# A change to a kernel

A Trainium2 kernel in raw Bass. Each change is traced through the code before it is run; then its result is given, and at the end why.

## The inputs

From the reference program:

~~~python
kernel_name = 'mk_audio_tower_d1_tok_audfeat1024_r4_acee5c'
~~~

The reference program's inputs, by name, type and shape:

~~~text
x: float32 [128, 125, 256]
L0_tok_Wv: float32 [256, 256]
L0_tok_bv: float32 [256]
L0_tok_Wo: float32 [256, 256]
L0_tok_bo: float32 [256]
L0_tok_decay_w: float32 [32]
L0_attn_log_dt: float32 [256]
L0_attn_log_A_real: float32 [256, 32]
L0_attn_A_imag: float32 [256, 32]
L0_attn_C: float32 [256, 32, 2]
L0_attn_D: float32 [256]
L0_ffn_rW1: float32 [256, 1024]
L0_ffn_rb1: float32 [1024]
L0_ffn_rW2: float32 [1024, 1024]
L0_ffn_rb2: float32 [1024]
L0_ffn_rW3: float32 [1024, 8]
L0_ffn_rb3: float32 [8]
L0_ffn_eW1: float32 [8, 256, 1024]
L0_ffn_eb1: float32 [8, 1024]
L0_ffn_eW2: float32 [8, 1024, 256]
L0_ffn_eb2: float32 [8, 256]
~~~

## The kernel

This version passes the check below. Parts that the changes do not touch are left out, as marked.

~~~python
from contextlib import ExitStack
import concourse.bass as bass
from concourse import mybir
F32 = mybir.dt.float32
F32R = mybir.dt.float32r
BF16 = mybir.dt.bfloat16
I32 = mybir.dt.int32
ALU = mybir.AluOpType
ACT = mybir.ActivationFunctionType
AX = mybir.AxisListType.X
P = 128
B, TIN, C = 128, 125, 256
T = TIN + 1
TAPS = 32
NM = 32
CC = C // P
HID = 1024
HC = HID // P
E = 8
CAP = int(T / E * 1.25)
SL = E * CAP
HSL = SL // 2
EPS = 1e-5
GB = 4
NG = B // GB
GT = GB * T
PAIRS = B // 2
# ... lines 28 to 35 stand in the diff
ROUND = 12582912.0
TWO_PI = 6.283185307179586
PI2_A = 6.28125
PI2_B = 0.0019350051879882812
PI2_C = 3.019915981956753e-07
PI_BELOW = 3.1415925
def wait(eng, sem, value):
    if isinstance(value, int) and value <= 0:
        return
    eng.wait_ge(sem, value)
def wait_apart(eng, sem, value, passed):
    wait(eng, sem, value)
    if not isinstance(value, int):
        eng.sem_inc(passed, 1)
class Chain:
    def __init__(self, eng, sem, base=0):
        self.eng, self.sem, self.base, self.n = eng, sem, base, 0
    def step(self, ins):
        ins.then_inc(self.sem, 1)
        self.n += 1
        self.eng.wait_ge(self.sem, self.base + self.n)
def split(chain, eng, hi, lo, src):
    chain.step(eng.tensor_copy(hi, src))
    chain.step(eng.tensor_tensor(lo, src, hi.bitcast(F32), ALU.subtract))
# ... lines 60 to 82 left out
def load_hankel(eng, scratch, hankel, i, s):
    n = HANKEL // HANKEL_SLOTS
    rows = bass.AP(scratch["kern"].tensor, (i * HANKEL + s * n) * LPAD, [[1, T], [LPAD, n], [1, P]])
    eng.dma_start(hankel["rows"][:, s * n:(s + 1) * n, :], rows).then_inc(hankel["loaded"][s], 16)
def phase_tokens(nc, A, scratch, xn, hankel):
    h1_dram, kern_dram, taps_dram = scratch["h1"], scratch["kern"], scratch["taps"]
    with ExitStack() as ctx:
        def sb(name, shape, dt=F32):
            return ctx.enter_context(nc.sbuf_tensor(name, shape, dt))
        def sem(name):
            return ctx.enter_context(nc.semaphore(name))
# ... lines 94 to 116 left out
        h1 = xn
        stats = sb("stats", [T, 2 * STEP, 6])
        mv = sb("mv", [T, 2 * STEP, 2])
        var = sb("var", [T, 2 * STEP])
        rstd = sb("rstd", [T, 2 * STEP])
        newton = sb("newton", [T, 2 * STEP])
        shift = sb("shift", [T, 2 * STEP])
        far_space = ExitStack()
        def far(name, shape, dt=F32):
            return far_space.enter_context(nc.sbuf_tensor(name, shape, dt, side="right"))
# ... lines 127 to 150 left out
        hankel["rows"] = hankel["space"].enter_context(nc.sbuf_tensor("rows_in", [T, HANKEL, P], F32, side="right"))
        ps_s = [ctx.enter_context(nc.psum_tensor(f"ps_s{n}", [P, 512], F32)) for n in range(STEP)]
        ps_h = [ctx.enter_context(nc.psum_tensor(f"ps_h{n}", [P, 512], F32)) for n in range(STEP)]
# ... lines 154 to 192 left out
        def _(sp):
            sp.dma_start(wo[:], A["L0_tok_Wo"].rearrange("(k p) n -> p k n", p=P)).then_inc(weights_in, 16)
            sp.dma_start(wv[:], A["L0_tok_Wv"].rearrange("(k p) n -> p k n", p=P)).then_inc(weights_in, 16)
            sp.dma_start(bo_row[:], A["L0_tok_bo"].rearrange("(a n) -> a n", a=1)).then_inc(weights_in, 16)
# ... lines 197 to 222 left out
        def _(pool):
# ... lines 224 to 292 left out
            for c in range(CC):
                last = pool.tensor_tensor(kern[:, c, 127:128], kern[:, c, 127:128], d_skip[:, c:c + 1], ALU.add)
# ... lines 295 to 298 left out
        def _(act):
# ... lines 300 to 307 left out
            act.dma_start(conv_rev[:], bass.AP(taps_dram.tensor, 0, [[1, TIN], [1, T]])).then_inc(conv_in, 16)
            act.dma_start(logs[:, 0:2], A["L0_attn_log_dt"].rearrange("(c p) -> p c", p=P),
                          allow_slow_non_contiguous=True).then_inc(modes_in, 16)
            act.dma_start(logs[:, 2:2 + CC * NM].rearrange("p (c n) -> p c n", c=CC),
                          A["L0_attn_log_A_real"].rearrange("(c p) n -> p c n", p=P)).then_inc(modes_in, 16)
            act.dma_start(a_im[:], A["L0_attn_A_imag"].rearrange("(c p) n -> p c n", p=P)).then_inc(modes_in, 16)
            act.dma_start(c_in[:], A["L0_attn_C"].rearrange("(c p) n r -> p c n r", p=P)).then_inc(modes_in, 16)
# ... lines 315 to 351 left out
        def _(dve):
# ... lines 353 to 424 left out
            def turn(i, conv=True, proj=True):
                if conv:
                    for k in range(STEP):
                        u = i * STEP + k
                        dve.wait_ge(s_hi_ready, u + 1)
                        dve.tensor_tensor(s_lo[:, k], ps_s[k][:, 0:2 * CC * T], s_hi[:, k].bitcast(F32),
                                          ALU.subtract).then_inc(s_lo_ready, 1)
                if proj:
                    for k in range(STEP):
                        v = (i - 1) * STEP + k
                        wait_apart(dve, h1_ready, v + 1, passed_dve)
                        for j in range(2):
                            b = h1[:, bass.ds(2 * v + j, 1), :].rearrange("p o c -> p (o c)")
                            dve.bn_stats(stats[:, 2 * k + j, :], b).then_inc(stats_done, 1)
                    v = (i - 1) * STEP
                    wait_apart(dve, stats_done, 2 * (v + STEP), passed_dve)
                    for n in range(2 * STEP):
                        dve.bn_aggr(mv[:, n, :], stats[:, n, :]).then_inc(aggr_done, 1)
# ... lines 443 to 456 left out
        def _(pe):
            pe.wait_ge(consts_made, 3)
            pe.wait_ge(weights_in, 80)
            for m in range(CC):
                for e in range(CC):
                    last = pe.transpose(ps_w[m][:, e * P:(e + 1) * P], wo[:, e, m * P:(m + 1) * P], ident[:])
            last.then_inc(woT_done, 1)
# ... lines 464 to 467 left out
            for d in range(CC):
                for m in range(CC):
                    last = pe.matmul(ps_w[d][:, 0:C], wv[:, m, d * P:(d + 1) * P], woT[:, m, :],
                                     start=(m == 0), stop=(m == CC - 1))
            last.then_inc(w_done, 1)
            pe.wait_ge(weights_ready, 2)
            def turn(i, conv_=True, proj=True):
                if conv_:
                    for k in range(STEP):
# ... lines 477 to 479 left out
                        for j in range(2):
                            for c in range(CC):
                                n = (j * CC + c) * T
                                last = pe.matmul(ps_s[k][:, n:n + T], x_in[:, k, j, c * P:(c + 1) * P], conv[:],
                                                 start=True, stop=True)
                        last.then_inc(conv_done, 1)
                if proj:
                    for k in range(STEP):
# ... lines 488 to 491 left out
                        for j in range(2):
                            for c in range(CC):
                                n = (j * CC + c) * T
                                last = matmul3(pe, ps_h[k][0:T, j * C:(j + 1) * C], s_hi[:, k, n:n + T],
                                               s_lo[:, k, n:n + T], w_hi[:, c, :], w_lo[:, c, :], False,
                                               j == 1 and c == CC - 1)
                        last.then_inc(proj_done, 1)
            turn(0, proj=False)
            turn(1)
            with pe.Fori(2, TURNS) as i:
                turn(i)
# ... lines 503 to 509 stand in the diff
    assert UNITS * CH == HANKEL and SLOTS == HANKEL_SLOTS
# ... lines 511 to 517 stand in the diff
        y_stored = ctx.enter_context(nc.semaphore("y_stored"))
# ... lines 519 to 529 stand in the diff
                for s in range(SLOTS):
                    wait(sp, toep_ready, (i - 1) * SLOTS + s + 1)
                    load_hankel(sp, scratch, hankel, i, s)
# ... lines 533 to 542 stand in the diff
                for s in range(SLOTS):
                    dve.wait_ge(toep_loaded[s], 16 * (i + 1))
                    wait_apart(dve, y_done, (i - 1) * UNITS + (s + 1) * LD, passed_dve)
                    h = slice(s * LD * CH, (s + 1) * LD * CH)
                    dve.tensor_copy(toep[:, h, :], rows_in[:, h, T - 1::-1]).then_inc(toep_ready, 1)
            turn(0)
            with dve.Fori(1, TURNS_B) as i:
                turn(i)
        @block.tensor
        def _(pe):
            def turn(i):
# ... lines 554 to 563 stand in the diff
            with pe.Fori(1, TURNS_B) as i:
                turn(i)
        @block.scalar
        def _(act):
            def turn(i):
# ... lines 569 to 583 stand in the diff
    MM = 4
    with ExitStack() as ctx:
        def sb(name, shape, dt=F32, side="left"):
# ... lines 587 to 610 stand in the diff
        prob = sb("prob", [T, GB, E])
        key = sb("key", [T, GB, E])
        first = sb("first", [T, GB, E])
        rest = sb("rest", [T, GB, E])
        chosen = sb("chosen", [T, GB, E])
# ... lines 616 to 625 stand in the diff
        ps_r = ctx.enter_context(nc.psum_tensor("ps_r", [P, 512], F32))
        logit_ps = ps_r[0:T, 0:GB * 2 * E].rearrange("p (b e) -> p b e", b=GB)
        pos_ps = ps_r[0:T, GB * 2 * E:GB * 3 * E]
        h1_in = sem("c_h1_in")
        y_in = sem("c_y_in")
# ... lines 631 to 664 left out
        raw2_in = [sem(f"raw2_in{k}") for k in range(HC)]
        hi_done = sem("router_hi_done")
        w1_ready = sem("w1_ready")
        w2_ready = sem("w2_ready")
        w3_ready = sem("w3_ready")
# ... lines 670 to 675 stand in the diff
        def bank_of(piece):
            n = piece % 3 * SL
            return ps_x[piece // 3][:, n:n + SL]
        def w2_low(eng, k):
            eng.wait_ge(hi_done, k + 2)
            eng.tensor_tensor(w["w2_lo"][:, k], raw["w2"][:, k], w["w2_hi"][:, k].bitcast(F32), ALU.subtract)\
               .then_inc(w2_ready, 1)
        def groups(eng, turn, before, after):
            before()
            turn(0, route=False)
            turn(1)
            with eng.Fori(2, NG - 1) as g:
# ... lines 688 to 691 left out
        def _(sp):
            def load(g):
                wait(sp, h2_ready, g)
                sp.dma_start(h1[:], h1_dram[:, bass.ds(g * GB, GB), :]).then_inc(h1_in, 16)
                sp.dma_start(y[:], y_dram[:, bass.ds(g * GB, GB), :]).then_inc(y_in, 16)
            def store_h2(g):
                wait(sp, h2_ready, g + 1)
                sp.dma_start(h2_dram[:, bass.ds(g * GB, GB), :], h2[:]).then_inc(h2_stored, 16)
            def store_rows(g):
# ... lines 701 to 714 stand in the diff
            load(2)
            def turn(g):
                store_rows(g - 1)
                store_h2(g + 1)
                load(g + 2)
# ... lines 720 to 722 left out
            store_rows(NG - 3)
            store_h2(NG - 1)
            store_rows(NG - 2)
            store_rows(NG - 1)
            sp.wait_ge(h2_stored, 16 * NG)
# ... lines 728 to 733 stand in the diff
            pool.affine_select(out=w["ident"][:], in_=w["ident"][:], compare_op=ALU.not_equal, fill=1.0, base=0,
                               pattern=[[-1, P]], channel_multiplier=1).then_inc(consts_ready, 1)
            pool.wait_ge(made, 2)
            pool.affine_select(out=w["earlier"][:], in_=w["earlier"][:], compare_op=ALU.is_gt, fill=0.0, base=0,
                               pattern=[[1, T]], channel_multiplier=-1).then_inc(consts_ready, 1)
            pool.iota(w["rank"][:], pattern=[[0, GB], [-1, E]], base=E, channel_multiplier=0,
# ... lines 740 to 746 stand in the diff
            def norm(g):
                wait(act, norm_ready, g + 1)
                wait(act, rest_ready, g)
                wait(act, xT_done, g)
                for b in range(GB):
                    act.activation(x2[:, b], h2[:, b], ACT.Identity, bias=shift[:, b:b + 1], scale=rstd[:, b:b + 1])\
                       .then_inc(norm_done, 1)
            def copy_xT(g):
                wait(act, xT_done, g + 1)
                for c in range(CC):
                    act.copy(xT_hi[:, c], ps_x[c][:, 0:GT]).then_inc(xT_hi_ready, 1)
            def relus(g, layer, tiles):
                bias = w["rb1"] if layer == 0 else w["rb2"]
                for t in tiles:
                    n = g * TILES + layer * NT + t
                    act.wait_ge(tile_done, n + 1)
                    wait(act, lo_ready, n - RELU + 1)
                    act.activation(relu[:, t % RELU], ps_m[t % MM][:, 0:GT], ACT.Relu,
                                   bias=bias[:, t:t + 1]).then_inc(relu_done, 1)
            def copy_logT(g):
                wait(act, logT_done, g + 1)
                act.copy(logT[:], ps_l[0:2 * E, 0:GT]).then_inc(logT_copied, 1)
# ... lines 769 to 771 left out
            def copy_rows(g):
                wait(act, rows_done, g + 1)
                wait(act, rows_stored, 16 * g)
                for n in range(PIECES):
                    act.copy(rows[:, n // GB, :, n % GB, :], bank_of(n).rearrange("p (e s) -> p e s", e=E))\
                       .then_inc(rows_copied, 1)
            def part0(g):
                wait(act, rows_done, g)
                wait(act, norm_done, GB * (g + 1))
                act.copy(x2_part[0][:], x2[:]).then_inc(part0_ready, 1)
            def part1(g):
# ... lines 783 to 791 stand in the diff
                relus(g, 1, [1, 2, 3])
                if route:
                    copy_rows(g - 1)
                part0(g)
                relus(g, 1, [4])
# ... lines 797 to 799 left out
                relus(g, 1, [5])
                if prep:
                    copy_xT(g + 1)
                relus(g, 1, [6, 7])
            def w2_high(chunks):
                for k in chunks:
# ... lines 806 to 818 stand in the diff
                exps(NG - 1)
                copy_rows(NG - 1)
            groups(act, turn, before, after)
        @block.vector
        def _(dve):
            def stats_of(g):
                wait(dve, h1_in, 16 * (g + 1))
                wait(dve, y_in, 16 * (g + 1))
                wait(dve, h2_stored, 16 * g)
                wait(dve, norm_done, GB * g)
                dve.tensor_tensor(h2[:], h1[:], y[:], ALU.add).then_inc(h2_ready, 1)
                wait(dve, h2_ready, g + 1)
                for b in range(GB):
                    dve.bn_stats(stats[:, b, :], h2[:, b]).then_inc(stats_done, 1)
                wait_apart(dve, stats_done, GB * (g + 1), passed_dve)
                for b in range(GB):
                    dve.bn_aggr(mv[:, b, :], stats[:, b, :]).then_inc(aggr_done, 1)
                wait(dve, aggr_done, GB * (g + 1))
                ch = Chain(dve, prep_chain, g * RSTD_STEPS)
                rstd_steps(ch, dve, mv[:, :, 1], var[:], rstd[:], newton[:])
                dve.scalar_tensor_tensor(shift[:], mv[:, :, 0], -1.0, rstd[:], ALU.mult, ALU.mult)\
                   .then_inc(norm_ready, 1)
            def split_xT(g):
                wait(dve, xT_hi_ready, CC * (g + 1))
                for c in range(CC):
                    dve.tensor_tensor(xT_lo[:, c], ps_x[c][:, 0:GT], xT_hi[:, c].bitcast(F32), ALU.subtract)\
                       .then_inc(xT_ready, 1)
            def splits(g, layer, tiles):
                hi, lo = (a1_hi, a1_lo) if layer == 0 else (a2_hi, a2_lo)
                for t in tiles:
# ... lines 849 to 852 left out
                    dve.tensor_copy(hi[:, t], relu[:, t % RELU]).then_inc(hi_ready, 1)
# ... lines 854 to 856 left out
            def rest_of_x2(g):
                wait(dve, part0_ready, g + 1)
                wait(dve, part2_ready, g)
                dve.tensor_tensor(x2_rest[:], x2[:], x2_part[0][:], ALU.subtract).then_inc(rest_ready, 1)
            def part2(g):
                wait(dve, part1_ready, g + 1)
                dve.tensor_tensor(x2_part[2][:], x2_rest[:], x2_part[1][:], ALU.subtract).then_inc(part2_ready, 1)
# ... lines 864 to 871 left out
            def choose(g):
                ch = Chain(dve, route_chain, g * ROUTE_STEPS)
                wait(dve, logit_done, g + 1)
                bias = w["rb3"][0:T, :].rearrange("p (o e) -> p o e", o=1).to_broadcast((T, GB, E))
# ... lines 876 to 878 left out
                dve.tensor_tensor(logit[:], logit[:], over_e(m1), ALU.subtract).then_inc(exp_ready, 1)
# ... lines 880 to 888 left out
                dve.tensor_tensor(gate[:, bass.ds(g * GB * E, GB * E)].rearrange("p (b e) -> p b e", b=GB),
                                  prob[:], chosen[:], ALU.mult)
                assert ch.n == ROUTE_STEPS - 1
            def slots(g):
                at = place[:, bass.ds(g * GB * E, GB * E)]
# ... lines 894 to 896 left out
                dve.tensor_tensor(at, pos_ps, key[:].rearrange("p b e -> p (b e)"), ALU.add)\
                   .then_inc(place_ready, 1)
                wait(dve, place_ready, g + 1)
                wait(dve, rows_done, g)
                dve.tensor_tensor(onehot[:], w["slot_no"][0:T],
# ... lines 902 to 908 stand in the diff
                splits(g, 1, [1])
                if prep:
                    stats_of(g + 1)
                splits(g, 1, [2])
                if route:
                    slots(g - 1)
# ... lines 915 to 921 left out
                splits(g, 1, [6, 7])
            def before():
                dve.wait_ge(hi_done, 1)
                dve.tensor_tensor(w["w1_lo"][:], raw["w1"][:], w["w1_hi"][:].bitcast(F32), ALU.subtract)\
# ... lines 926 to 938 stand in the diff
            groups(dve, turn, before, after)
        @block.tensor
        def _(pe):
            def transpose_x2(g):
# ... lines 943 to 945 left out
                for c in range(CC):
                    for b in range(GB):
                        last = pe.transpose(ps_x[c][:, b * T:(b + 1) * T], x2[:, b, c * P:(c + 1) * P],
                                            w["ident"][0:T, 0:T])
                last.then_inc(xT_done, 1)
            def layer(g, n_layer, tiles):
                w_hi, w_lo = (w["w1_hi"], w["w1_lo"]) if n_layer == 0 else (w["w2_hi"], w["w2_lo"])
                x_hi, x_lo = (xT_hi, xT_lo) if n_layer == 0 else (a1_hi, a1_lo)
                chunks = CC if n_layer == 0 else HC
                for t in tiles:
                    n = g * TILES + n_layer * NT + t
# ... lines 957 to 959 left out
                    for k in range(chunks):
                        if n_layer == 1 and t == 0:
                            wait(pe, lo_ready, g * TILES + k + 1)
                        o = slice(t * P, (t + 1) * P)
                        last = matmul3(pe, ps_m[t % MM][:, 0:GT], w_hi[:, k, o], w_lo[:, k, o], x_hi[:, k], x_lo[:, k],
                                       k == 0, k == chunks - 1)
                    last.then_inc(tile_done, 1)
            def logits(g):
                wait(pe, lo_ready, (g + 1) * TILES)
                wait(pe, rows_copied, PIECES * g)
                for k in range(HC):
                    pe.matmul(ps_l[0:2 * E, 0:GT], w["w3"][:, k, :], a2_hi[:, k], start=(k == 0), stop=False)
                    last = pe.matmul(ps_l[0:E, 0:GT], w["w3"][:, k, 0:E], a2_lo[:, k], start=False, stop=(k == HC - 1))
                last.then_inc(logT_done, 1)
            def transpose_logits(g):
                wait(pe, logT_copied, g + 1)
                wait_apart(pe, onehot_ready, g, passed_pe)
                for b in range(GB):
                    last = pe.transpose(ps_r[0:T, b * 2 * E:(b + 1) * 2 * E], logT[:, b * T:(b + 1) * T],
                                        w["ident"][0:2 * E, 0:2 * E])
                last.then_inc(logit_done, 1)
# ... lines 981 to 983 left out
            def gather(g):
                wait(pe, onehot_ready, g + 1)
                wait(pe, part2_ready, g + 1)
                for n in range(PIECES):
                    c, b = n // GB, n % GB
                    hot = onehot[:, b * E:(b + 1) * E, :].rearrange("p e s -> p (e s)")
                    for part in range(3):
                        last = pe.matmul(bank_of(n), x2_part[part][:, b, c * P:(c + 1) * P], hot, start=(part == 0),
                                         stop=(part == 2))
                last.then_inc(rows_done, 1)
            def turn(g, route=True, prep=True):
                layer(g, 0, range(NT))
                if route:
                    logits(g - 1)
                else:
                    pe.wait_ge(w2_ready, HC)
                    pe.wait_ge(w3_ready, 1)
                    pe.wait_ge(consts_ready, 4)
                layer(g, 1, [0])
                if route:
                    transpose_logits(g - 1)
                layer(g, 1, [1, 2])
                if route:
                    positions(g - 1)
                layer(g, 1, [3])
                if route:
# ... lines 1010 to 1014 left out
            def before():
                pe.wait_ge(consts_ready, 1)
# ... lines 1017 to 1024 left out
def phase_experts(nc, A, scratch, w):
    rows_dram, out_dram = scratch["rows"], scratch["slots"]
    SPT = 4
    TPE = -(-CAP // SPT)
    MM = 4
    RELU = 4
    N = SPT * B
# ... lines 1032 to 1034 left out
    with ExitStack() as ctx:
        def sb(name, shape, dt=F32):
            return ctx.enter_context(nc.sbuf_tensor(name, shape, dt))
        def sem(name):
            return ctx.enter_context(nc.semaphore(name))
        w1_raw = sb("w1_raw", [P, CC, HID])
        w2_raw = sb("w2_raw", [P, HC, C])
        w1_hi = [sb(f"d_w1_hi{n}", [P, CC, HID], F32R) for n in range(2)]
        w1_lo = [sb(f"d_w1_lo{n}", [P, CC, HID], F32R) for n in range(2)]
        w2_hi = [sb(f"d_w2_hi{n}", [P, HC, C], F32R) for n in range(2)]
        w2_lo = [sb(f"d_w2_lo{n}", [P, HC, C], F32R) for n in range(2)]
        rows = sb("d_rows", [P, CC, B * CAP])
# ... lines 1047 to 1050 left out
        relu = sb("d_relu", [P, RELU, N])
# ... lines 1052 to 1055 left out
        ps_m = [ctx.enter_context(nc.psum_tensor(f"ps_d{n}", [P, 512], F32)) for n in range(MM)]
        ps_o = [ctx.enter_context(nc.psum_tensor(f"ps_o{n}", [P, 512], F32)) for n in range(SPT)]
# ... lines 1058 to 1089 left out
        def _(sp):
# ... lines 1091 to 1096 left out
            def load_b2(e, q):
                sp.dma_start(b2[:, q], A["L0_ffn_eb2"][bass.ds(e, 1)].to_broadcast((P, C))).then_inc(b2_in[q], 16)
# ... lines 1099 to 1102 left out
            def store(e, j):
                for r in range(slots_of(j)):
                    wait(sp, out_ready, e * CAP + j * SPT + r + 1)
                    sp.dma_start(out_dram[bass.ds(e * CAP + j * SPT + r, 1)].rearrange("o b c -> b (o c)"), out[:, r])\
                      .then_inc(out_stored[r], 16)
            for c in range(CC):
                sp.dma_start(w1_raw[:, c], A["L0_ffn_eW1"][0, c * P:(c + 1) * P]).then_inc(first_in[c], 16)
            sp.dma_start(b1_rows[:], A["L0_ffn_eb1"].rearrange("e (k p) -> (e k) p", p=P)).then_inc(b1_in, 16)
            load_rows(0)
            sp.dma_start(w2_raw[:], A["L0_ffn_eW2"][0].rearrange("(k p) n -> p k n", p=P)).then_inc(first_in[CC], 16)
            def turn(i, first=False, last=False):
                for q in range(2):
                    e = 2 * i + q
                    for j in range(TPE):
                        if j == 0:
                            wait(sp, out_ready, (e - 1) * CAP)
# ... lines 1119 to 1130 left out
        def _(pool):
            def split_w(e, q):
                wait(pool, w_in, 32 * e)
                wait_apart(pool, out_done, (e - 1) * CAP, passed_pool)
                pool.tensor_copy(w1_hi[q][:], w1_raw[:]).then_inc(w_hi_done, 1)
                pool.tensor_copy(w2_hi[q][:], w2_raw[:]).then_inc(w_hi_done, 1)
                wait(pool, w_hi_done, 2 * e)
                pool.tensor_tensor(w1_lo[q][:], w1_raw[:], w1_hi[q][:].bitcast(F32), ALU.subtract).then_inc(w_ready, 1)
                pool.tensor_tensor(w2_lo[q][:], w2_raw[:], w2_hi[q][:].bitcast(F32), ALU.subtract).then_inc(w_ready, 1)
# ... lines 1140 to 1167 left out
        def _(act):
            for c in range(CC):
                act.wait_ge(first_in[c], 16)
                act.copy(w1_hi[0][:, c], w1_raw[:, c]).then_inc(first_hi, 1)
            act.wait_ge(b1_done, 1)
            act.copy(b1[:], ps_m[0][:, 0:E * HC]).then_inc(b1_ready, 1)
            act.wait_ge(rows_in, 16)
            for c in range(CC):
                act.copy(x_hi[0][:, c].rearrange("p (s b) -> p s b", s=SPT), first_tile(c)).then_inc(first_hi, 1)
            act.wait_ge(first_in[CC], 16)
            act.copy(w2_hi[0][:], w2_raw[:]).then_inc(first_hi, 1)
            act.wait_ge(b1_ready, 1)
            def turn(i, first=False, last=False):
                for q in range(2):
                    for j in range(TPE):
                        e, n = 2 * i + q, slots_of(j) * B
                        for t in range(HC):
                            m = (e * TPE + j) * HC + t
                            act.wait_ge(tile_done, m + 1)
                            wait_apart(act, lo_ready, m - RELU + 1, passed_act)
                            act.activation(relu[:, t % RELU, 0:n], ps_m[t % MM][:, 0:n], ACT.Relu,
                                           bias=b1[:, bass.ds(e * HC + t, 1)]).then_inc(relu_done, 1)
            in_turns(act, turn)
        @block.vector
        def _(dve):
            def splits(e, j, q):
                n, s = slots_of(j) * B, (q * TPE + j) % 2
                for t in range(HC):
                    m = (e * TPE + j) * HC + t
                    dve.wait_ge(relu_done, m + 1)
                    dve.tensor_copy(a_hi[s][:, t, 0:n], relu[:, t % RELU, 0:n]).then_inc(hi_ready, 1)
                    dve.wait_ge(hi_ready, m + 1)
                    dve.tensor_tensor(a_lo[s][:, t, 0:n], relu[:, t % RELU, 0:n], a_hi[s][:, t, 0:n].bitcast(F32),
                                      ALU.subtract).then_inc(lo_ready, 1)
            def add_bias(e, j, q):
                if j == 0:
                    wait(dve, b2_in[q], 16 * (e // 2 + 1) if isinstance(e, int) else 8 * (e - q) + 16)
                for r in range(slots_of(j)):
                    wait(dve, out_done, e * CAP + j * SPT + r + 1)
# ... lines 1207 to 1225 left out
            dve.tensor_tensor(w2_lo[0][:], w2_raw[:], w2_hi[0][:].bitcast(F32), ALU.subtract).then_inc(w_ready, 1)
# ... lines 1227 to 1229 left out
        def _(pe):
# ... lines 1231 to 1233 left out
            def layer1(e, j, q):
                n, s = slots_of(j) * B, (q * TPE + j) % 2
                wait(pe, x_ready, e * TPE + j + 1)
                if j == 0:
                    wait(pe, w_ready, 1 if isinstance(e, int) and e == 0 else 2 * (e + 1))
                for t in range(HC):
                    m = (e * TPE + j) * HC + t
                    wait(pe, relu_done, m - MM + 1)
                    for k in range(CC):
                        o = slice(t * P, (t + 1) * P)
                        last = matmul3(pe, ps_m[t % MM][:, 0:n], w1_hi[q][:, k, o], w1_lo[q][:, k, o],
                                       x_hi[s][:, k, 0:n], x_lo[s][:, k, 0:n], k == 0, k == CC - 1)
                    last.then_inc(tile_done, 1)
            def layer2(e, j, q):
# ... lines 1248 to 1251 left out
                for r in range(slots_of(j)):
# ... lines 1253 to 1258 left out
                    for k in range(HC):
                        last = matmul3(pe, ps_o[r][:, 0:C], a_hi[s][:, k, rows_at], a_lo[s][:, k, rows_at],
                                       w2_hi[q][:, k], w2_lo[q][:, k], k == 0, k == HC - 1)
                    last.then_inc(out_done, 1)
# ... lines 1263 to 1271 left out
def phase_combine(nc, scratch, w, place, gate, result):
    h2_dram, slots_dram = scratch["h2"], scratch["slots"]
    STEP_E = 4
    TURNS_E = NG // STEP_E
    with ExitStack() as ctx:
        def sb(name, shape, dt=F32):
            return ctx.enter_context(nc.sbuf_tensor(name, shape, dt))
        def sem(name):
            return ctx.enter_context(nc.semaphore(name))
        hot = sb("e_hot", [T, STEP_E, GB * E, CAP])
        mix = sb("e_mix", [T, STEP_E, GB * E, CAP])
        mixT = sb("e_mixT", [HSL, STEP_E, 2, GT])
        slots = sb("e_slots", [HSL, STEP_E, 2, GB * C])
        h2 = sb("e_h2", [T, STEP_E, GB, C])
        out = sb("e_out", [T, STEP_E, GB, C])
        ps_t = [[ctx.enter_context(nc.psum_tensor(f"ps_t{n}{h}", [P, 512], F32)) for h in range(2)] for n in range(2)]
        ps_c = [[ctx.enter_context(nc.psum_tensor(f"ps_c{n}{h}", [P, 512], F32)) for h in range(2)] for n in range(2)]
        slots_in = [sem(f"slots_in{n}") for n in range(STEP_E)]
# ... lines 1290 to 1297 left out
        block = ctx.enter_context(nc.Block())
        def in_turns(eng, turn):
            turn(0, mixing=False)
            turn(1)
            with eng.Fori(2, TURNS_E) as i:
                turn(i)
            turn(TURNS_E, mix=False)
        @block.sync
# ... lines 1306 to 1313 stand in the diff
            def turn(i, load_next=True):
                for k in range(STEP_E):
                    g = i * STEP_E + k
                    wait(sp, out_ready, 2 * (g + 1))
                    sp.dma_start(result[bass.ds(g * GB, GB)].rearrange("b t c -> t b c"), out[:, k])\
                      .then_inc(out_stored[k], 16)
                    if load_next:
                        load(g + STEP_E, k)
# ... lines 1322 to 1327 left out
        def _(pool):
            def turn(i):
                for k in range(STEP_E):
                    g = i * STEP_E + k
                    span = bass.ds(g * GB * E, GB * E)
                    wait(pool, mixT_done, g - STEP_E + 1)
                    over = (T, GB * E, CAP)
                    wait(pool, hot_done, g + 1)
                    pool.tensor_tensor(mix[:, k], hot[:, k],
                                       gate[:, span].rearrange("p (n o) -> p n o", o=1).to_broadcast(over),
# ... lines 1338 to 1342 left out
        def _(pe):
            def turn(i, mix=True, mixing=True):
                for k in range(STEP_E):
                    if mix:
# ... lines 1347 to 1349 left out
                        for h in range(2):
                            for b in range(GB):
                                at = mix_at(k, b, h)
                                last = pe.transpose(ps_t[k % 2][h][0:HSL, b * T:(b + 1) * T], at, w["ident"][0:T, 0:T])
                        last.then_inc(mixT_done, 1)
# ... lines 1355 to 1361 stand in the diff
                                last = pe.matmul(ps_c[k % 2][b // 2][0:T, b % 2 * C:(b % 2 + 1) * C],
                                                 mixT[:, k, h, b * T:(b + 1) * T], slots[:, k, h, b * C:(b + 1) * C],
                                                 start=(h == 0), stop=(h == 1))
                        last.then_inc(sum_done, 1)
            def mix_at(k, b, h):
# ... lines 1367 to 1369 left out
        def _(act):
            def turn(i):
                for k in range(STEP_E):
# ... lines 1373 to 1375 left out
                    for h in range(2):
                        act.copy(mixT[:, k, h], ps_t[k % 2][h][0:HSL, 0:GT]).then_inc(mixT_ready, 1)
# ... lines 1378 to 1381 left out
        def _(dve):
            def hot_of(g, k):
                wait(dve, mix_ready, g - STEP_E + 1)
                at = place[:, bass.ds(g * GB * E, GB * E)].rearrange("p (n o) -> p n o", o=1)
                dve.tensor_tensor(hot[:, k], w["slot_no"][0:T], at.to_broadcast((T, GB * E, CAP)),
                                  ALU.is_equal).then_inc(hot_done, 1)
            def turn(i, mix=True, mixing=True, ahead=True):
                for k in range(STEP_E):
                    if mix and (ahead or k + 2 < STEP_E):
                        hot_of(i * STEP_E + k + 2, (k + 2) % STEP_E)
                    if mixing:
# ... lines 1393 to 1396 left out
                        for n in range(2):
                            dve.tensor_tensor(out[:, k, 2 * n:2 * n + 2],
                                              ps_c[k % 2][n][0:T, :].rearrange("p (b c) -> p b c", b=2),
                                              h2[:, k, 2 * n:2 * n + 2], ALU.add).then_inc(out_ready, 1)
# ... lines 1401 to 1408 left out
def build(nc, A, result):
    scratch = {
        "taps": nc.dram_tensor("taps_scratch", (1, LPAD), F32).ap(),
        "kern": nc.dram_tensor("kern_scratch", (C, LPAD), F32).ap(),
        "h1": nc.dram_tensor("h1_scratch", (T, B, C), F32).ap(),
        "y": nc.dram_tensor("y_scratch", (T, B, C), F32).ap(),
        "h2": nc.dram_tensor("h2_scratch", (T, B, C), F32).ap(),
        "rows": nc.dram_tensor("rows_scratch", (P, CC * E, B * CAP), F32).ap(),
        "slots": nc.dram_tensor("slots_scratch", (SL, B, C), F32).ap(),
    }
    with ExitStack() as ctx:
        def sb(name, shape, dt=F32):
            return ctx.enter_context(nc.sbuf_tensor(name, shape, dt))
        far_space = ExitStack()
        hankel = {"space": far_space, "loaded": [ctx.enter_context(nc.semaphore(f"toep_loaded{n}"))
# ... lines 1424 to 1445 stand in the diff
        "L0_attn_log_A_real", "L0_attn_A_imag", "L0_attn_C", "L0_attn_D", "L0_ffn_rW1", "L0_ffn_rb1", "L0_ffn_rW2",
        "L0_ffn_rb2", "L0_ffn_rW3", "L0_ffn_rb3", "L0_ffn_eW1", "L0_ffn_eb1", "L0_ffn_eW2", "L0_ffn_eb2"]
def kernel(**inputs):
    import numpy as _np
# ... lines 1450 to 1453 left out
    for name in _INS:
        a = _np.ascontiguousarray(inputs[name])
        arrays[f"in_{name}"] = a
        args[name] = nc.dram_tensor(f"in_{name}", a.shape, mybir.dt.from_np(a.dtype), kind="ExternalInput").ap()
    result = nc.dram_tensor("result", (B, T, C), F32, kind="ExternalOutput").ap()
# ... lines 1459 to 1461 left out
~~~

## The check

Each version is built for the chip and then run in the instruction-level simulator with its race detector on. The run must end, and the outputs must be finite and agree with the reference within bounds. A version can fail by a data race, a semaphore race, a deadlock, NaN or inf, wrong values, a read of memory that it has not written, or a refusal by the build. The simulator fills memory that was never written with NaN and refuses most reads of bytes that still belong to an earlier tile. The race detector takes semaphore waits and drains, with what follows from them, as order. Queue order serves between TensorE's matmuls and transposes, except in the row-tile case below; on another engine it does not order a compute instruction's write after an earlier compute instruction's read, whatever the distance. It also counts as data races, when nothing orders them, two engines on one PSUM bank and 32-partition quadrant, reads included; two matmuls from different row tiles of one tiling mode into one bank and quadrant; and two Pool instructions in which different Q7 cores both read or both write the same 16 partitions, the cores being counted from each operand's start partition. A wait on an engine's compute instruction covers its earlier compute instructions. Most reads of SBUF or PSUM bytes last written under another tensor's name are refused, padding included.

## Change 1, to the kernel above

~~~diff
--- before.py
+++ after.py
@@ -28,8 +28,8 @@
 STEP = 4
 TURNS = PAIRS // STEP
 LPAD = 256
-HANKEL = 32
-HANKEL_SLOTS = 4
+HANKEL = 64
+HANKEL_SLOTS = 8
 LOG2E = 1.4426950408889634
 LN2_HI = 0.693145751953125
 LN2_LO = 1.4286068203094172e-06
@@ -503,7 +503,8 @@
             turn(TURNS, conv_=False)
 def phase_states(nc, A, scratch, xn, hankel, raw1):
     CH = 4
-    UNITS = 8
+    UNITS = 16
+    BANKS = 8
     TURNS_B = C // (CH * UNITS)
     LD = 2
     SLOTS = UNITS // LD
@@ -511,7 +512,7 @@
     y_dram, rows_in, toep_loaded = scratch["y"], hankel["rows"], hankel["loaded"]
     with ExitStack() as ctx:
         toep = ctx.enter_context(nc.sbuf_tensor("toep", [T, UNITS * CH, T], F32))
-        ps = [ctx.enter_context(nc.psum_tensor(f"ps_y{n}", [P, CH, P], F32)) for n in range(UNITS)]
+        ps = [ctx.enter_context(nc.psum_tensor(f"ps_y{n}", [P, CH, P], F32)) for n in range(BANKS)]
         toep_ready = ctx.enter_context(nc.semaphore("toep_ready"))
         y_done = ctx.enter_context(nc.semaphore("y_done"))
         y_ready = ctx.enter_context(nc.semaphore("y_ready"))
@@ -519,11 +520,6 @@
         raw_in = ctx.enter_context(nc.semaphore("raw_in"))
         passed_dve = ctx.enter_context(nc.semaphore("b_passed_dve"))
         block = ctx.enter_context(nc.Block())
-        def store_y(eng, half):
-            c = slice(half * P, (half + 1) * P)
-            for n in range(4):
-                b = slice(n * B // 4, (n + 1) * B // 4)
-                eng.dma_start(y_dram[:, b, c], xn[:, b, c]).then_inc(y_stored, 16)
         @block.sync
         def _(sp):
             def turn(i):
@@ -533,10 +529,8 @@
             with sp.Fori(1, TURNS_B) as i:
                 turn(i)
             sp.dma_start(raw1[:], A["L0_ffn_rW1"].rearrange("(k p) n -> p k n", p=P)).then_inc(raw_in, 16)
-            sp.wait_ge(y_ready, C // CH)
-            store_y(sp, 1)
             sp.wait_ge(raw_in, 16)
-            sp.wait_ge(y_stored, 128)
+            sp.wait_ge(y_stored, 64)
         @block.vector
         def _(dve):
             def turn(i):
@@ -554,10 +548,10 @@
                 for n in range(UNITS):
                     if n % LD == 0:
                         pe.wait_ge(toep_ready, i * SLOTS + n // LD + 1)
-                    wait(pe, y_ready, (i - 1) * UNITS + n + 1)
+                    wait(pe, y_ready, i * UNITS + n - BANKS + 1)
                     for c in range(CH):
                         h = (i * UNITS + n) * CH + c
-                        last = pe.matmul(ps[n][0:T, c, :], toep[:, n * CH + c, :], xn[:, :, bass.ds(h, 1)].rearrange("p b o -> p (b o)"),
+                        last = pe.matmul(ps[n % BANKS][0:T, c, :], toep[:, n * CH + c, :], xn[:, :, bass.ds(h, 1)].rearrange("p b o -> p (b o)"),
                                          start=True, stop=True)
                     last.then_inc(y_done, 1)
             turn(0)
@@ -569,15 +563,17 @@
                 for n in range(UNITS):
                     h = (i * UNITS + n) * CH
                     act.wait_ge(y_done, i * UNITS + n + 1)
-                    act.copy(xn[:, :, bass.ds(h, CH)], ps[n][0:T].rearrange("p h b -> p b h")).then_inc(y_ready, 1)
+                    act.copy(xn[:, :, bass.ds(h, CH)], ps[n % BANKS][0:T].rearrange("p h b -> p b h")).then_inc(y_ready, 1)
             turn(0)
             with act.Fori(1, TURNS_B // 2) as i:
                 turn(i)
             act.wait_ge(y_ready, C // CH // 2)
-            store_y(act, 0)
+            for n in range(4):
+                b = slice(n * B // 4, (n + 1) * B // 4)
+                act.dma_start(y_dram[:, b, 0:P], xn[:, b, 0:P]).then_inc(y_stored, 16)
             with act.Fori(TURNS_B // 2, TURNS_B) as i:
                 turn(i)
-def phase_router(nc, A, scratch, w, raw, place, gate):
+def phase_router(nc, A, scratch, w, raw, y_left, place, gate):
     h1_dram, y_dram, h2_dram, rows_dram = scratch["h1"], scratch["y"], scratch["h2"], scratch["rows"]
     NT = HC
     RELU = 4
@@ -587,24 +583,14 @@
             return ctx.enter_context(nc.sbuf_tensor(name, shape, dt, side=side))
         def sem(name):
             return ctx.enter_context(nc.semaphore(name))
-        h1 = sb("c_h1", [T, GB, C])
-        y = sb("c_y", [T, GB, C])
-        h2 = sb("c_h2", [T, GB, C])
-        x2 = sb("c_x2", [T, GB, C])
+        a1_hi = sb("a1_hi", [P, HC, GT], F32R)
+        a1_lo = sb("a1_lo", [P, HC, GT], F32R)
+        w["w2_hi"] = sb("w2_hi", [P, HC, HID], F32R)
+        w["w2_lo"] = sb("w2_lo", [P, HC, HID], F32R)
         x2_part = [sb(f"x2_part{n}", [T, GB, C], BF16) for n in range(3)]
         x2_rest = sb("x2_rest", [T, GB, C])
-        stats = sb("c_stats", [T, GB, 6])
-        mv = sb("c_mv", [T, GB, 2])
-        var = sb("c_var", [T, GB])
-        rstd = sb("c_rstd", [T, GB])
-        newton = sb("c_newton", [T, GB])
-        shift = sb("c_shift", [T, GB])
-        xT_hi = sb("xT_hi", [P, CC, GT], F32R)
-        xT_lo = sb("xT_lo", [P, CC, GT], F32R)
-        relu = sb("relu", [P, RELU, GT], side="right")
-        a2_hi = sb("a2_hi", [P, HC, GT], F32R, side="right")
-        a2_lo = sb("a2_lo", [P, HC, GT], F32R, side="right")
-        raw3 = sb("raw3", [P, HC, E])
+        rows = sb("rows", [P, CC, E, GB, CAP])
+        onehot = sb("onehot", [T, GB * E, CAP], BF16)
         logT = sb("logT", [2 * E, GT])
         logit = sb("logit", [T, GB, E])
         ex = sb("ex", [T, GB, E])
@@ -616,10 +602,26 @@
         chosen_bf = sb("chosen_bf", [T, GB * E], BF16)
         m1 = sb("m1", [T, GB])
         m2 = sb("m2", [T, GB])
-        onehot = sb("onehot", [T, GB * E, CAP], BF16)
-        rows = sb("rows", [P, CC, E, GB, CAP])
-        a1_hi = sb("a1_hi", [P, HC, GT], F32R)
-        a1_lo = sb("a1_lo", [P, HC, GT], F32R)
+        w["w1_hi"] = sb("w1_hi", [P, CC, HID], F32R)
+        w["w1_lo"] = sb("w1_lo", [P, CC, HID], F32R)
+        w["w3"] = sb("w3", [P, HC, 2 * E], F32R)
+        w["rb1"], w["rb2"], w["rb3"] = sb("rb1", [P, HC]), sb("rb2", [P, HC]), sb("rb3", [P, E])
+        raw3 = sb("raw3", [P, HC, E])
+        h1 = sb("c_h1", [T, GB, C])
+        y = sb("c_y", [T, GB, C])
+        h2 = sb("c_h2", [T, GB, C])
+        x2 = sb("c_x2", [T, GB, C])
+        stats = sb("c_stats", [T, GB, 6])
+        mv = sb("c_mv", [T, GB, 2])
+        var = sb("c_var", [T, GB])
+        rstd = sb("c_rstd", [T, GB])
+        newton = sb("c_newton", [T, GB])
+        shift = sb("c_shift", [T, GB])
+        xT_hi = sb("xT_hi", [P, CC, GT], F32R)
+        xT_lo = sb("xT_lo", [P, CC, GT], F32R)
+        a2_hi = sb("a2_hi", [P, HC, GT], F32R, side="right")
+        a2_lo = sb("a2_lo", [P, HC, GT], F32R, side="right")
+        relu = sb("relu", [P, RELU, GT], side="right")
         ps_m = [ctx.enter_context(nc.psum_tensor(f"ps_m{n}", [P, 512], F32)) for n in range(MM)]
         ps_x = [ctx.enter_context(nc.psum_tensor(f"ps_x{n}", [P, 512], F32)) for n in range(3)]
         ps_l = ps_x[2]
@@ -670,6 +672,11 @@
         made = sem("router_consts")
         consts_ready = sem("router_consts_ready")
         block = ctx.enter_context(nc.Block())
+        LEFT = [slice(0, 16), slice(112, B), slice(16, 48), slice(48, 80), slice(80, 112)]
+        left_stored = [sem(f"left_stored{n}") for n in range(len(LEFT))]
+        def left_gone(eng, upto):
+            for n in range(upto + 1):
+                eng.wait_ge(left_stored[n], 16)
         TILES = 2 * NT
         ROUTE_STEPS = 19
         PIECES = GB * CC
@@ -701,14 +708,23 @@
                 wait(sp, rows_copied, PIECES * (g + 1))
                 sp.dma_start(rows_dram[:, :, bass.ds(g * GB * CAP, GB * CAP)],
                              rows[:].rearrange("p c e b s -> p (c e) (b s)")).then_inc(rows_stored, 16)
-            load(0)
-            for k in range(HC):
-                sp.dma_start(raw["w2"][:, k], A["L0_ffn_rW2"][k * P:(k + 1) * P]).then_inc(raw2_in[k], 16)
+            def store_left(n):
+                sp.dma_start(y_dram[:, LEFT[n], P:C], y_left[:, LEFT[n], P:C]).then_inc(left_stored[n], 16)
+            sp.dma_start(h1[:], h1_dram[:, 0:GB, :]).then_inc(h1_in, 16)
+            store_left(0)
+            store_left(1)
+            sp.wait_ge(left_stored[0], 16)
+            sp.dma_start(y[:], y_dram[:, 0:GB, :]).then_inc(y_in, 16)
             sp.dma_start(raw3[:], A["L0_ffn_rW3"].rearrange("(k p) n -> p k n", p=P)).then_inc(small_in, 16)
             for name, dst in (("L0_ffn_rb1", w["rb1"]), ("L0_ffn_rb2", w["rb2"])):
                 sp.dma_start(dst[:], A[name].rearrange("(k p) -> p k", p=P),
                              allow_slow_non_contiguous=True).then_inc(small_in, 16)
             sp.dma_start(w["rb3"][:], bass.AP(A["L0_ffn_rb3"].tensor, 0, [[0, P], [1, E]])).then_inc(small_in, 16)
+            for n in range(2, len(LEFT)):
+                store_left(n)
+            for k in range(HC):
+                sp.dma_start(raw["w2"][:, k], A["L0_ffn_rW2"][k * P:(k + 1) * P]).then_inc(raw2_in[k], 16)
+            left_gone(sp, len(LEFT) - 1)
             store_h2(0)
             load(1)
             store_h2(1)
@@ -728,6 +744,7 @@
             sp.wait_ge(rows_stored, 16 * NG)
         @block.gpsimd
         def _(pool):
+            left_gone(pool, 0)
             pool.memset(w["ident"][:], 0.0).then_inc(made, 1)
             pool.memset(w["earlier"][:], 1.0).then_inc(made, 1)
             pool.wait_ge(made, 1)
@@ -740,7 +757,8 @@
                       allow_small_or_imprecise_dtypes=True).then_inc(consts_ready, 1)
             pool.iota(w["slot_no"][:], pattern=[[0, GB * E], [1, CAP]], base=0, channel_multiplier=0,
                       allow_small_or_imprecise_dtypes=True).then_inc(consts_ready, 1)
-            for k in range(3):
+            left_gone(pool, 4)
+            for k in range(0, 6, 2):
                 w2_low(pool, k)
         @block.scalar
         def _(act):
@@ -783,9 +801,19 @@
                 wait(act, rest_ready, g + 1)
                 act.copy(x2_part[1][:], x2_rest[:]).then_inc(part1_ready, 1)
             def turn(g, route=True, prep=True):
-                relus(g, 0, range(NT))
                 if route:
+                    relus(g, 0, range(NT))
                     copy_logT(g - 1)
+                else:
+                    relus(g, 0, range(4))
+                    left_gone(act, 3)
+                    w2_high(range(2))
+                    relus(g, 0, [4, 5])
+                    w2_high([2, 3])
+                    relus(g, 0, [6, 7])
+                    w2_high(range(4, HC))
+                    act.copy(w["w3"][:, :, 0:E], raw3[:]).then_inc(hi_done, 1)
+                    left_gone(act, 4)
                 relus(g, 1, [0])
                 if route:
                     exps(g - 1)
@@ -806,13 +834,11 @@
                     act.wait_ge(raw2_in[k], 16)
                     act.copy(w["w2_hi"][:, k], raw["w2"][:, k]).then_inc(hi_done, 1)
             def before():
+                left_gone(act, 1)
                 act.copy(w["w1_hi"][:], raw["w1"][:]).then_inc(hi_done, 1)
-                w2_high(range(3))
                 norm(0)
                 copy_xT(0)
-                w2_high(range(3, HC))
                 act.wait_ge(small_in, 64)
-                act.copy(w["w3"][:, :, 0:E], raw3[:]).then_inc(hi_done, 1)
                 act.wait_ge(w1_ready, 1)
             def after():
                 copy_logT(NG - 1)
@@ -902,7 +928,18 @@
                                   at.rearrange("p (n o) -> p n o", o=1).to_broadcast((T, GB * E, CAP)),
                                   ALU.is_equal).then_inc(onehot_ready, 1)
             def turn(g, route=True, prep=True):
+                if not route:
+                    left_gone(dve, 2)
                 splits(g, 0, range(NT))
+                if not route:
+                    left_gone(dve, 4)
+                    for k in (1, 3, 5, 6, 7):
+                        w2_low(dve, k)
+                    dve.wait_ge(hi_done, HC + 2)
+                    dve.tensor_tensor(w["w3"][:, :, E:2 * E], raw3[:], w["w3"][:, :, 0:E].bitcast(F32), ALU.subtract)\
+                       .then_inc(w3_ready, 1)
+                    dve.wait_ge(consts_ready, 4)
+                    dve.wait_ge(w2_ready, HC)
                 splits(g, 1, [0])
                 if route:
                     choose(g - 1)
@@ -926,13 +963,6 @@
                    .then_inc(w1_ready, 1)
                 stats_of(0)
                 split_xT(0)
-                for k in range(3, HC):
-                    w2_low(dve, k)
-                dve.wait_ge(hi_done, HC + 2)
-                dve.tensor_tensor(w["w3"][:, :, E:2 * E], raw3[:], w["w3"][:, :, 0:E].bitcast(F32), ALU.subtract)\
-                   .then_inc(w3_ready, 1)
-                dve.wait_ge(consts_ready, 4)
-                dve.wait_ge(w2_ready, HC)
             def after():
                 choose(NG - 1)
                 slots(NG - 1)
@@ -1306,8 +1336,9 @@
         def _(sp):
             def load(g, k):
                 for h in range(2):
-                    rows = slots_dram[h * HSL:(h + 1) * HSL, bass.ds(g * GB, GB), :].rearrange("s b c -> s (b c)")
-                    sp.dma_start(slots[:, k, h], rows).then_inc(slots_in[k], 16)
+                    for r in (slice(0, 64), slice(64, HSL)):
+                        rows = slots_dram[h * HSL + r.start:h * HSL + r.stop, bass.ds(g * GB, GB), :]
+                        sp.dma_start(slots[r, k, h], rows.rearrange("s b c -> s (b c)")).then_inc(slots_in[k], 16)
                 sp.dma_start(h2[:, k], h2_dram[:, bass.ds(g * GB, GB), :]).then_inc(h2_in[k], 16)
             for k in range(STEP_E):
                 load(k, k)
@@ -1355,7 +1386,7 @@
                     if mixing:
                         g = (i - 1) * STEP_E + k
                         wait(pe, mixT_ready, 2 * (g + 1))
-                        wait(pe, slots_in[k], 32 * i)
+                        wait(pe, slots_in[k], 64 * i)
                         wait(pe, out_ready, 2 * (g - 1))
                         for b in range(GB):
                             for h in range(2):
@@ -1424,22 +1455,16 @@
                                                  for n in range(HANKEL_SLOTS)]}
         with nc.sbuf_tensor("xn", [T, B, C], F32) as xn:
             phase_tokens(nc, A, scratch, xn, hankel)
-            raw = {"w1": far_space.enter_context(nc.sbuf_tensor("raw_w1", [P, CC, HID], F32, side="right"))}
-            phase_states(nc, A, scratch, xn, hankel, raw["w1"])
-            raw["w2"] = far_space.enter_context(nc.sbuf_tensor("raw_w2", [P, HC, HID], F32, side="right"))
+            raw1 = far_space.enter_context(nc.sbuf_tensor("raw_w1", [P, CC, HID], F32, side="right"))
+            phase_states(nc, A, scratch, xn, hankel, raw1)
         far_space.close()
+        with nc.sbuf_tensor("raw_w2", [P, HC, HID], F32, side="right") as raw2:
+            raw = {"w1": raw1, "w2": raw2}
         place = sb("place", [T, B * E])
         gate = sb("gate", [T, B * E])
         w = {"ident": sb("ident", [P, P]), "earlier": sb("earlier", [T, T], BF16),
              "slot_no": sb("slot_no", [P, GB * E, CAP]), "rank": sb("rank", [P, GB, E])}
-        with ExitStack() as router:
-            def rsb(name, shape, dt=F32R):
-                return router.enter_context(nc.sbuf_tensor(name, shape, dt))
-            w |= {"w1_hi": rsb("w1_hi", [P, CC, HID]), "w1_lo": rsb("w1_lo", [P, CC, HID]),
-                  "w2_hi": rsb("w2_hi", [P, HC, HID]), "w2_lo": rsb("w2_lo", [P, HC, HID]),
-                  "w3": rsb("w3", [P, HC, 2 * E]),
-                  "rb1": rsb("rb1", [P, HC], F32), "rb2": rsb("rb2", [P, HC], F32), "rb3": rsb("rb3", [P, E], F32)}
-            phase_router(nc, A, scratch, w, raw, place, gate)
+        phase_router(nc, A, scratch, w, raw, xn, place, gate)
         phase_experts(nc, A, scratch, w)
         phase_combine(nc, scratch, w, place, gate, result)
 _INS = ["x", "L0_tok_Wv", "L0_tok_bv", "L0_tok_Wo", "L0_tok_bo", "L0_tok_decay_w", "L0_attn_log_dt",
~~~

### Trace

1. The diff, hunk by hunk.
 - Constants: `HANKEL` 32→64, `HANKEL_SLOTS` 4→8.
 - States: `UNITS` 16, `BANKS` 8. `toep` grows, `ps` stays at 8 banks, and the `y_ready` wait is re-based.
 - States: `store_y` goes. Only columns 0:128 of `y` are stored, so `y_stored` ends at 64.
 - Router allocations are reordered on the left. On the right the order is now `a2_hi`, `a2_lo`, `relu`.
 - `LEFT`, `left_stored`, `left_gone` and `store_left` are new; the other half of `y` is stored from the released `xn`.
 - SP: first loads reordered, `raw["w2"]` loads later. Pool: `left_gone`, even `w2_low` chunks. ACT: `w2_high` moves into turn 0. DVE: odd `w2_low` chunks, plus 6, and `w3` move there.
 - Combine: `slots` loads are split at partition 64, and the wait is 64·i.
 - Build: `raw_w1` stays in `far_space`; `raw_w2` is allocated after `far_space.close()` and released at once.

2. States trips. TURNS_B = 256/(4·16) = 4, SLOTS = 8.
 - PE turn 0: n=0..7 wait on values ≤ 0; n=8 waits `y_ready` ≥ 1, the evacuation of unit 0, which used the same bank 0.
 - Turn 1, n=0 waits 16−8+1 = 9, unit 8 of turn 0, again bank 0. Turn 3, n=15 waits 48+15−7 = 56, unit 55, bank 7.
 - `toep` slot s at turn i waits `y_done` (i−1)·16+2(s+1), the units that read that slot. `rows_in` is reloaded after `toep_ready` (i−1)·8+s+1.
 - ACT runs turns 0 and 1, waits `y_ready` 32 (128 columns), and stores 0:128 by four DMAs: 64. These counts close.

3. Space in states: `xn` 128·256·4 = 131072, `toep` 64·126·4 = 32256, `rows_in` 64·128·4 = 32768, `raw_w1` 8192. The total is 204288, under about 208 KiB, with about 8,500 to spare. PSUM holds 8 tiles of 2 KiB. This fits.

4. Left map in the router, bytes per partition. `place` and `gate` 8192, `ident` 512, `earlier` 256 after padding, `slot_no` 2432 and `rank` 128 end at 11520. Then:
 - `a1_hi` to 27648, `a1_lo` to 43776;
 - `w2_hi` to 76544, `w2_lo` to 109312;
 - `x2_part` to 115456, `x2_rest` to 119552, `rows` to 124416, `onehot` to 125632, `logT` to 127648;
 - the small tiles to 128672, `w1_hi` to 136864, `w1_lo` to 145056;
 - `w3`, biases and `raw3` to 145920, `h1`, `y`, `h2`, `x2` to 162304, statistics to 162560, `xT` to 170624.
 The right side takes 16128+16128+8064 = 40320. The total is 210944, under about 212,800 by about 1,900. With the live `raw_w1` reaching 40960 from the top it is still clear by about 1,200.

5. Is any leftover row of `xn` (1024 bytes each) overwritten before its store?
 - `ident` to `rank` lie in rows 8..11: `left_gone(pool, 0)`.
 - `a1` covers rows 11..42, LEFT 0 and 2: DVE waits `left_gone(dve, 2)`.
 - `w2_hi` covers rows 42..74, LEFT 2 and 3: `left_gone(act, 3)`.
 - `w2_lo` covers rows 74..106, LEFT 3 and 4: Pool and DVE both wait 4.
 - `w1_hi` starts in row 125, LEFT 1: `left_gone(act, 1)`. `w1_lo`, at 136864, is past `xn`.
 - `x2_part[0]` is written in `part0`, after `left_gone(act, 4)`.
 Each store has its own semaphore with a wait for 16, which the Trainium skill's DMA page names as the point where all the data has landed. The left overlay closes.

6. Right side: which bytes belong to whom? Offsets are from the top, lower addresses more negative.
 - `rows_in` is [−32768, 0) and `raw_w1`, entered next, [−40960, −32768).
 - `far_space.close()` frees both. `raw_w2`, 8·1024·4 = 32768, becomes [−32768, 0). Its `with` ends after `raw = {"w1": raw1, "w2": raw2}`, so its space is free again.
 - Router: `a2_hi` [−16128, 0), `a2_lo` [−32256, −16128), `relu` [−40320, −32256).
 GT = 504, so one `a2` tile is 16128 rather than 16384. The pair is 512 bytes short of `raw_w2`, and `relu` reaches into it over [−32768, −32256).
 One `relu` slot is 2016 bytes; slot 3 is [−34272, −32256). The shared bytes are `relu[:, 3, 376:504]` and `raw_w2[:, 0, 0:128]`.

7. Is `relu` over `raw_w1` ordered? ACT reads `raw["w1"]` itself, DVE reads it for `w1_lo`, and ACT ends `before()` with `act.wait_ge(w1_ready, 1)`. Those reads precede every `relu` write. The `a2` tiles lie on `raw_w2` and are written in layer 1, after `dve.wait_ge(w2_ready, HC)`. Both close.

8. Are the 512 shared bytes ordered? The writer of `raw_w2` chunk 0 is SP: `sp.dma_start(raw["w2"][:, k], ...).then_inc(raw2_in[k], 16)`. Before issuing it, SP waits only for `left_stored[0]`; nothing from ACT's tiles.
 The writer of `relu` slot 3 in turn 0 is ACT: `relus(g, 0, range(4))`, t=3, waiting `tile_done` 4 and `lo_ready` ≤ 0. ACT's earlier waits are `left_gone(act, 1)`, norm and transpose counts, `small_in` 64 and `w1_ready`; none covers `raw2_in[0]`. `small_in` is incremented by the bias and `raw3` DMAs, which SP issues before this one, so it gives no order for this one.
 ACT first waits `raw2_in[0]` in `w2_high(range(2))`, after that write. So the DMA write and the ACT write of the same bytes have no order either way: a data race. DVE's `tensor_copy(hi[:, t], relu[:, t % RELU])` at t=3 likewise meets the DMA write.

9. Would the later use be sound even if the timing happened to be kind? With the DMA landing before relu t=3, `act.copy(w["w2_hi"][:, 0], raw["w2"][:, 0])` reads bytes last written as `relu`. With it landing after, `relu` data for t=3 may be destroyed before DVE reads it. Further on, `relus(g, 0, [6, 7])` writes slot 3 at t=7 after `lo_ready` ≥ 4, while Pool's `w2_low(pool, 0)` reads `raw["w2"][:, 0]` after `left_gone(pool, 4)` and `hi_done` ≥ 2. Nothing makes ACT wait for that Pool read, so this is a second unordered pair.

10. Could padding remove the overlap? 16128 is a multiple of 32, 64, 128 and 256. Only 512-byte rounding would lift each `a2` tile to 16384, and nothing printed rounds so far.

11. Remaining counts. `hi_done`: w1 is 1, chunk k gives k+2, w3 gives 10 = HC+2. `w2_ready`: Pool 0, 2, 4 and DVE 1, 3, 5, 6, 7 make 8. Turn 0 has no cycle: ACT's `w2_high` needs only SP loads, and PE's layer 1 needs `w2_ready`, whose producers wait for ACT and SP alone. In combine, HSL = 76, pieces 64 and 12, four DMAs of 16 per turn: 64·i is the full count.

12. Weighing: banks, counts, the left overlay and space hold. The right-side overlap of 512 bytes lacks an order on every schedule, first between the `raw_w2` chunk 0 load and the `relu` write at t=3. The refused read of step 9 comes later on ACT's queue than that write. The forecast is a data race.

Verdict before the run: it fails with a data race (chance of passing: 10 in 100).

### Result

The version read memory that it had not written, or went out of bounds.

~~~text
RuntimeError: Attempt to read data for sbuf tensor raw_w2 (id: 73) accessed memory that's potentially conflicting with
  - relu (line 583, 
~~~

## Trying a fix

Step 8 found this fault, and step 9 the refused read. The message's `raw_w2` (id 73) is the tensor read; line 583 belongs to `relu`, after which the text is cut. Step 6 gives the 512 shared bytes. `relu` must stay clear of `raw_w2`; the left side's free space supplies that without another wait.

~~~diff
--- before.py
+++ after.py
@@ -622,5 +622,5 @@
         a2_hi = sb("a2_hi", [P, HC, GT], F32R, side="right")
         a2_lo = sb("a2_lo", [P, HC, GT], F32R, side="right")
-        relu = sb("relu", [P, RELU, GT], side="right")
+        relu = sb("relu", [P, RELU, GT])
         ps_m = [ctx.enter_context(nc.psum_tensor(f"ps_m{n}", [P, 512], F32)) for n in range(MM)]
         ps_x = [ctx.enter_context(nc.psum_tensor(f"ps_x{n}", [P, 512], F32)) for n in range(3)]
~~~

By step 4, `relu` now runs from 170624 to 178688 on the left. `raw_w2` starts at about 212,800 - 32768, so about 1,400 bytes separate them, and the total stays 210944. `relu` still lies over part of `raw_w1`, whose reads `act.wait_ge(w1_ready, 1)` covers; the `a2` tiles still wait for `w2_ready`. The risks are padding missing from the left map and a fault in left-out lines that the refusal hid. Passing is likely. Chance of passing: 86 in 100.

The patched version passed the check.

The run confirms that the check passes once `relu` lies outside `raw_w2`; the patched version was not run on a chip. It does not show which instruction made the refused read, nor the data race of step 8. The patch cures the fault by address and adds no wait. It keeps the change's order of loads and gives up only the placement of `relu` on the right. The printed lines show no other place to mend.

## Why change 1 failed

The rule that refuses the read is the check's: most reads of bytes last written under another tensor's name are refused. The reader is likely ACT's `act.copy(w["w2_hi"][:, k], raw["w2"][:, k])` for chunk 0, with the load landed before the slot 3 write; only Pool's `w2_low(pool, 0)` reads those bytes otherwise, and it comes later.

Before the change, `relu` was the first tile on the right, so it lay on the old `rows_in`, clear of `raw_w2`. Two tiles did lie on `raw_w2`: the end of `a1_lo` on the left and `a2_lo` on the right. DVE splits into both, and it waited for `w2_ready` in `before()`, ahead of every split.

By the code a chip could be harmed: a load that lands before the slot 3 write lets relu values into the weights, and one that lands after it but before DVE has read the slot destroys relu values.

The trace in hindsight. Steps 6, 8 and 9 reach the overlap and the refused read. Step 12 chose wrongly: "The refused read of step 9 comes later on ACT's queue than that write. The forecast is a data race." It assumed that a race present on every schedule is also reported first. The run stopped on the read; no message shows the race, though the printed waits do leave that pair unordered.

Step 9 had the better evidence. On ACT the copy of chunk 0 always follows the slot 3 write, while SP may issue that load after only `sp.wait_ge(left_stored[0], 16)`. If it lands before the write, the refusal follows at that copy, and the check lists such reads as a separate failure.

Step 9's second pair, slot 3 at t=7 against Pool's read, is not in the patched version, since `relu` no longer overlaps `raw_w2`. Step 11 is too narrow where it says that ACT's `w2_high` needs only SP loads: on ACT it stands behind `relus(g, 0, range(4))`, which waits for PE's `tile_done`. Its conclusion holds, since PE runs those layer 0 tiles before it waits for `w2_ready`.

To carry over. When tiles are reordered over a released buffer that is still in use, compute each overlap in bytes. Check that the old tensor's load and all its reads are ordered before the new owner's first write, or that the load is ordered after the new owner's last use and the reads come before any further write by it. If one engine writes the new tile and then reads the old one, and nothing makes the old one's load fall in between, a refused read is as possible a report as a data race.
